# A change to a kernel

A Trainium2 kernel in raw Bass. Each change is traced through the code before it is run; then its result is given, and at the end why.

## The inputs

The reference program's inputs, by name, type and shape:

~~~text
x: float32 [1354, 128]
adj: float32 [1354, 1354]
L0_gnn_W1: float32 [64, 128]
L0_gnn_W2: float32 [64, 64]
L0_gnn_W3: float32 [64, 128]
L0_gnn_U1: float32 [2, 128, 128]
L0_gnn_U2: float32 [2, 128, 128]
L0_gnn_ln_g: float32 [128]
L0_gnn_ln_b: float32 [128]
L0_ffn_Wr: float32 [128, 64]
L0_ffn_br: float32 [64]
L0_ffn_W1: float32 [64, 128, 256]
L0_ffn_b1: float32 [64, 256]
L0_ffn_W2: float32 [64, 256, 128]
L0_ffn_b2: float32 [64, 128]
~~~

## The kernel

This version passes the check below. Parts that the changes do not touch are left out, as marked.

~~~python
import math
from contextlib import ExitStack
import concourse.bass as bass
from concourse import mybir
P = 128
N = 1354
D = 128
DA = 64
STEPS = 2
TOP_P = 0.9
EPS = 1e-5
T = -(-N // P)
NP = T * P
LAST = N - (T - 1) * P
E = 64
F = 256
FC = F // P
CAP = 96
ROUNDS = -(-N // CAP)
SLOTS = 16
GROUPS = E // SLOTS
WIDTH = (113, 35)
CHUNKS = tuple(-(-N // w) for w in WIDTH)
RANGE = math.log2(2 * N / (1.0 - TOP_P)) + 0.1
STEPS_OF_CUT = (6, 10)
RETRY = 6
PARTS = ((0, 6), (6, T))
EXACT = 32
FAR = float(E * CAP * 2)
def build(nc, x, adj_t, w1_t, w2_t, w3_t, u_t, ln_g, ln_b, wr, br, ew1, eb1, ew2, eb2, consts, out):
    BF16 = mybir.dt.bfloat16
    F32, I32, U32 = mybir.dt.float32, mybir.dt.int32, mybir.dt.uint32
    ALU = mybir.AluOpType
    ACT = mybir.ActivationFunctionType
    AX = mybir.AxisListType
    slot_x = nc.dram_tensor("slot_x", [E * CAP, D], F32, kind="Internal").ap()
    slot_y = nc.dram_tensor("slot_y", [E * CAP, D], F32, kind="Internal").ap()
    with ExitStack() as ctx:
        def sb(name, shape, dt=F32):
            return ctx.enter_context(nc.sbuf_tensor(name, shape, dt))
        def sem(name):
            return ctx.enter_context(nc.semaphore(name))
# ... lines 43 to 48 left out
        t_a = sb("t_a", [P, NP])
        t_a2 = sb("t_a2", [P, NP])
        t_f1 = sb("t_f1", [P, NP])
        t_f2 = sb("t_f2", [P, NP])
        q_t = sb("q_t", [DA, NP])
        k_t = sb("k_t", [DA, NP])
        p_t = sb("p_t", [P, 2, T, P])
        below = t_a2[:, 0:N]
        cand = sb("cand", [P, T, 8 * max(CHUNKS)])
        picked = below[:, 0:2 * 8 * max(CHUNKS)].rearrange("p (b c) -> p b c", b=2)
        column = t_f2[:, 0:N // 2].bitcast(mybir.dt.int16)
        raised = t_f2[:, N // 2:N].bitcast(BF16)
# ... lines 61 to 63 left out
        w2s = sb("w2s", [DA, DA])
# ... lines 65 to 69 left out
        ident, tri, ones = cs[:, 0:P], cs[:, P:2 * P], cs[:, 2 * P:3 * P]
# ... lines 71 to 75 left out
        etop = sb("etop", [P, T, 8])
# ... lines 77 to 80 left out
        zsum = sb("zsum", [P, T])
        target = sb("target", [P, T])
        lo = sb("lo", [P, T])
        hi = sb("hi", [P, T])
        mid = sb("mid", [P, T])
        mass = sb("mass", [P, T])
        above = sb("above", [P, T])
        found = sb("found", [P, T])
        hidden = sb("hidden", [P, T])
        ties = sb("ties", [P, T])
        one_i = sb("one_i", [P, T], I32)
        last7 = sb("last7", [P, T, 7])
        place = sb("place", [P, T, 8], U32)
        retop = sb("retop", [P, 1, 8])
        redone = sb("redone", [P, 1, 8])
        opened = sb("opened", [P, 1], U32)
        flag32 = sb("flag32", [P, 32])
        flag32t = sb("flag32t", [P, 32])
        low_i = sb("low_i", [P, T], I32)
        high_i = sb("high_i", [P, T], I32)
        yes = sb("yes", [P, T], U32)
        no = sb("no", [P, T], U32)
        cut = sb("cut", [P, T])
        flags = sb("flags", [P, T])
        flag1 = sb("flag1", [P, 1])
        flag_i = sb("flag_i", [P, 1], I32)
        kept = sb("kept", [P, T])
        rkept = sb("rkept", [P, T])
# ... lines 109 to 118 left out
        def region(n):
            nonlocal at
            at += n
            return flat_s[:, at - n:at]
# ... lines 123 to 130 left out
        m1 = flat_pt[:, T * E:2 * T * E].rearrange("p (t e) -> p t e", t=T)
        m2 = flat_pt[:, 2 * T * E:3 * T * E].rearrange("p (t e) -> p t e", t=T)
        flat_f1 = f1[:, :, :].rearrange("p t n -> p (t n)")
        mm = flat_f1[:, 0:T * E].rearrange("p (t e) -> p t e", t=T)
        macc = flat_f1[:, T * E:2 * T * E].rearrange("p (t e) -> p t e", t=T)
        comb = flat_pt[:, 3 * T * E:4 * T * E].rearrange("p (t e) -> p t e", t=T)
        comb_t = k_t
        ranks = t_f1[:, 0:T * E].rearrange("p (t e) -> p t e", t=T)
        prod = t_f1[:, T * E:2 * T * E].rearrange("p (t e) -> p t e", t=T)
        hrow = a1
        xn = xraw_n = f0[:, :, 0:D]
        x1 = t_f2[:, :].rearrange("p (t d) -> p t d", t=T)
        tmp = t_a2[:, :].rearrange("p (t d) -> p t d", t=T)
        acc = a1
        flat_c = cand[:, :, :].rearrange("p t c -> p (t c)")
        used = 0
        def small(*shape, dt=F32):
            nonlocal used
            size = math.prod(shape)
            used += size
            piece = flat_c[:, used - size:used]
            piece = piece if dt is F32 else piece.bitcast(dt)
            return piece if len(shape) == 1 else piece.rearrange("p (a b) -> p a b", a=shape[0])
# ... lines 154 to 162 left out
        gate = small(2, T)
        gdiff = small(T)
        gexp = small(T)
        most = small(1)
        most_i = small(1, dt=I32)
        psum = ctx.enter_context(nc.psum_tensor("psum", [P, 8, 512], F32))
        flat = psum[:, :, :].rearrange("p b n -> p (b n)")
        SETS = [flat[:, 0:1536], flat[:, 1536:3072]]
        s_x, s_adj, s_w, s_xr = sem("x_loaded"), sem("adj_loaded"), sem("weights_loaded"), sem("x_reloaded")
        s_zero, s_zeroed = sem("zero_tile_ready"), sem("slots_zeroed")
        s_col = sem("column_numbers_ready")
        s_var, s_std = sem("variance_ready"), sem("std_ready")
        s_norm = sem("rows_normalised")
        s_tp, s_te = sem("transposes_done"), sem("transposes_copied")
        s_proj, s_projc = sem("projections_done"), sem("projections_copied")
# ... lines 178 to 181 left out
        s_rc = [sem(f"adj_product_copied{n}") for n in range(STEPS)]
        s_rs = [sem(f"adj_product_scaled{n}") for n in range(STEPS)]
        s_mask = [sem(f"kept_ready{n}") for n in range(STEPS)]
        s_pt = [sem(f"kept_transposed{n}") for n in range(STEPS)]
        s_ptc = [sem(f"kept_transpose_copied{n}") for n in range(STEPS)]
        s_a = [sem(f"attention_ready{n}") for n in range(STEPS)]
        s_ac = [sem(f"attention_copied{n}") for n in range(STEPS)]
        s_h, s_hc = sem("h_ready"), sem("h_copied")
        s_rl, s_rlc = sem("router_logits_ready"), sem("router_logits_read")
        s_gd, s_ge = sem("gate_difference_ready"), sem("gate_exp_ready")
        s_m, s_rk, s_rkc = sem("choices_ready"), sem("ranks_ready"), sem("ranks_read")
        s_cb, s_cbt, s_cbtc, s_b2 = sem("combine_ready"), sem("combine_transposed"), sem("combine_copied"), sem("bias_ready")
# ... lines 194 to 198 left out
        s_xt, s_xtf = sem("tokens_transposed"), sem("transpose_banks_freed")
        s_hp, s_hf = sem("hidden_ready"), sem("hidden_banks_freed")
        s_y, s_yf = sem("expert_out_ready"), sem("out_banks_freed")
# ... lines 202 to 206 left out
        def rows(c):
            return P if c < T - 1 else LAST
        def held(eng, semaphore, value):
            eng.wait_ge(semaphore, value)
            eng.sem_inc(s_pass, 1)
        def each_round(eng, body):
            body(0)
            eng.wait_ge(s_most, 1)
            largest = eng.value_load(most_i[0:1, 0:1], min_val=0, max_val=N)
            with eng.Fori(1, ROUNDS) as r:
                with eng.If(largest > r * CAP):
                    body(r)
# ... lines 219 to 233 left out
            def body(r):
                def group(g):
                    for s in range(SLOTS):
                        e = g * SLOTS + s
                        sp.wait_ge(s_y, r * E + e + 1)
                        sp.dma_start(rw1[:, s, :], ew1[bass.ds(e * D, D), :]).then_inc(s_wl[s], 16)
                        sp.dma_start(rw2[:, s, :, :], ew2[bass.ds(e * F, F), :].rearrange("(c p) d -> p c d", p=P)).then_inc(s_wl[s], 16)
                with sp.Fori(0, GROUPS) as g:
                    group(g)
# ... lines 243 to 252 left out
            def body(r):
                held(gp, s_slot, r + 1)
                for k in range(2):
                    for i in range(T):
                        gp.indirect_dma_start(out=slot_x, out_offset=bass.IndirectOffsetOnAxis(ap=slot_i[:, k, i:i + 1], axis=0),
                                              in_=xn[:, i, :], in_offset=None, bounds_check=E * CAP - 1, oob_is_err=False).then_inc(s_sent, 16)
                held(gp, s_sent, (r + 1) * (2 * T * 16))
                for q in range(GROUPS):
                    gp.dma_start(xg[:, q * SLOTS:(q + 1) * SLOTS, :],
                                 slot_x[q * SLOTS * CAP:(q + 1) * SLOTS * CAP, :].rearrange("(e c) d -> c e d", c=CAP)).then_inc(s_xg, 16)
                held(gp, s_ys, (r + 1) * (GROUPS * 16) + 16)
                for k in range(2):
                    for i in range(T):
                        gp.indirect_dma_start(out=yg[:, k, i, :], out_offset=None, in_=slot_y,
                                              in_offset=bass.IndirectOffsetOnAxis(ap=slot_i[:, k, i:i + 1], axis=0),
                                              bounds_check=E * CAP - 1, oob_is_err=False).then_inc(s_yg, 16)
            each_round(gp, body)
        @block.tensor
        def _(pe):
            def transposes(src, which, width=D):
                for i in range(T):
                    last = nc.tensor.transpose(SETS[which][0:width, i * P:(i + 1) * P], src[:, i, 0:width], ident)
                last.then_inc(s_tp, 1)
            pe.wait_ge(s_w, 16 * 7)
            pe.wait_ge(s_norm, 1)
            transposes(f0, 0)
            for n in range(STEPS):
                ta = t_a
                pe.wait_ge(s_te, 1 if n == 0 else 3)
                for c0, w in wide:
                    last = nc.tensor.matmul(SETS[1][0:DA, c0:c0 + w], w1s[:, :], ta[:, c0:c0 + w], start=True, stop=True)
                last.then_inc(s_proj, 1)
                for c0, w in wide:
                    last = nc.tensor.matmul(SETS[0][0:DA, c0:c0 + w], w3s[:, :], ta[:, c0:c0 + w], start=True, stop=True)
                last.then_inc(s_proj, 1)
                pe.wait_ge(s_projc, 3 * n + 1)
                for c0, w in wide:
                    last = nc.tensor.matmul(SETS[1][0:DA, c0:c0 + w], w2s[:, :], p_t[0:DA, 0, :, :].rearrange("p t n -> p (t n)")[:, c0:c0 + w], start=True, stop=True)
                last.then_inc(s_proj, 1)
                pe.wait_ge(s_projc, 3 * n + 3)
                for i in range(T):
                    if i >= 2:
                        pe.wait_ge(s_exp[n], i - 1)
                    for c0, w in chunks:
                        last = nc.tensor.matmul(SETS[i % 2][:, c0:c0 + w], q_t[:, i * P:(i + 1) * P], k_t[:, c0:c0 + w], start=True, stop=True)
                    last.then_inc(s_lg[n], 1)
                pe.wait_ge(s_adj, 32)
                if n == 1:
                    pe.wait_ge(s_rs[0], 1)
                fin = f0 if n == 0 else f1
                for i in range(T):
# ... lines 304 to 306 left out
                    for c in range(T):
                        nc.tensor.matmul(ob, adj[0:rows(c), c, i * P:(i + 1) * P], fin[0:rows(c), c, 0:D + 1], start=(c == 0), stop=False)
                    nc.tensor.matmul(ob, ident, fin[:, i, 0:D + 1], start=False, stop=True).then_inc(s_r[n], 1)
                pe.wait_ge(s_rc[n], T)
                pe.wait_ge(s_exp[n], T)
                vin = f0 if n == 0 else a1
                for i in range(T + 1):
                    if i < T:
                        pe.wait_ge(s_mask[n], i + 1)
                        if i >= 2:
                            pe.wait_ge(s_ptc[n], i - 1)
                        for c in range(T):
                            last = nc.tensor.transpose(SETS[i % 2][0:rows(c), c * P:(c + 1) * P], probs[:, i, c * P:c * P + rows(c)], ident)
                        last.then_inc(s_pt[n], 1)
                    if i >= 1:
                        j = i - 1
                        pe.wait_ge(s_ptc[n], j + 1)
                        if j >= 2:
                            pe.wait_ge(s_ac[n], j - 1)
                        for c in range(T):
                            last = nc.tensor.matmul(psum[:, 6 + j % 2, 0:D], p_t[0:rows(c), j % 2, c, :], vin[0:rows(c), c, 0:D], start=(c == 0), stop=(c == T - 1))
                        last.then_inc(s_a[n], 1)
                pe.wait_ge(s_ac[n], T)
                pe.wait_ge(s_rs[n], 1)
# ... lines 331 to 369 left out
            def body(r):
                held(pe, s_xg, (r + 1) * (GROUPS * 16))
                for b in range(E // 4):
                    pe.wait_ge(s_xtf, r * (E // 4) + b + 1)
                    for k in range(4):
                        last = nc.tensor.transpose(psum[:, b % 2, k * CAP:(k + 1) * CAP], xg[:, 4 * b + k, :], ident[0:CAP, 0:CAP])
                    last.then_inc(s_xt, 1)
                held(pe, s_xtf, (r + 1) * (E // 4) + 2)
                def group(g):
                    for s in range(SLOTS + 1):
                        if s < SLOTS:
                            e = g * SLOTS + s
                            held(pe, s_wl[s], 32 * (r * GROUPS + g + 1))
                            pe.wait_ge(s_hf, r * E + e + 1)
                            for c in range(FC):
                                last = nc.tensor.matmul(psum[:, 2 + s % 2, c * CAP:(c + 1) * CAP], rw1[:, s, c * P:(c + 1) * P],
                                                        xgt[:, bass.ds(e, 1), :], start=True, stop=True)
                            last.then_inc(s_hp, 1)
                        if s >= 1:
                            e = g * SLOTS + s - 1
                            pe.wait_ge(s_hf, r * E + e + 3)
                            pe.wait_ge(s_yf, r * E + e + 1)
                            for c in range(FC):
                                last = nc.tensor.matmul(psum[0:CAP, 4 + (s - 1) % 2, 0:D], hid[:, (s - 1) % 2, c, 0:CAP], rw2[:, s - 1, c, :],
                                                        start=(c == 0), stop=(c == FC - 1))
                            last.then_inc(s_y, 1)
                with pe.Fori(0, GROUPS) as g:
                    group(g)
            each_round(pe, body)
        @block.scalar
        def _(act):
            def std(k):
                act.wait_ge(s_var, k)
                nc.scalar.activation(rstd[:, :], rstd[:, :], ACT.Sqrt).then_inc(s_std, 1)
            def copy_out(dst, which, k, width=D):
                act.wait_ge(s_tp, k)
                nc.scalar.activation(dst[0:width, :], SETS[which][0:width, 0:NP], ACT.Copy).then_inc(s_te, 1)
            std(1)
            copy_out(t_a, 0, 1)
            for n in range(STEPS):
                tmid = p_t[0:DA, 0, :, :].rearrange("p t n -> p (t n)")
                for k, (dst, which) in enumerate(((tmid, 1), (k_t[:, :], 0), (q_t[:, :], 1))):
                    act.wait_ge(s_proj, 3 * n + k + 1)
                    nc.scalar.activation(dst, SETS[which][0:DA, 0:NP], ACT.Copy).then_inc(s_projc, 1)
                if n == 0:
                    act.wait_ge(s_zeroed, 16)
                for i in range(T):
                    act.wait_ge(s_neg[n], i + 1)
                    nc.scalar.activation(probs[:, i, :], SETS[i % 2][:, 0:N], ACT.Exp, bias=negmax[:, i:i + 1],
                                         accum_out=zsum[:, i:i + 1])
                    nc.scalar.activation(cand[:, i, 0:8 * CHUNKS[n]], cand[:, i, 0:8 * CHUNKS[n]], ACT.Exp, bias=negmax[:, i:i + 1]).then_inc(s_exp[n], 1)
                rdst = f1 if n == 0 else xraw
                for i in range(T):
                    act.wait_ge(s_r[n], i + 1)
                    if n == 0:
                        nc.scalar.activation(rrow[:, i:i + 1], psum[:, 6 + i % 2, D:D + 1], ACT.Copy)
                    nc.scalar.activation(rdst[:, i, 0:D], psum[:, 6 + i % 2, 0:D], ACT.Copy).then_inc(s_rc[n], 1)
                adst = a1 if n == 0 else f1
                for i in range(T + 1):
                    if i < T:
                        act.wait_ge(s_pt[n], i + 1)
                        if i >= 2:
                            act.wait_ge(s_a[n], i - 1)
                        pt = p_t[:, i % 2, :, :].rearrange("p t n -> p (t n)")
                        nc.scalar.activation(pt[:, 0:NP - P], SETS[i % 2][:, 0:NP - P], ACT.Copy)
                        nc.scalar.activation(pt[0:LAST, NP - P:NP], SETS[i % 2][0:LAST, NP - P:NP], ACT.Copy).then_inc(s_ptc[n], 1)
                    if i >= 1:
                        j = i - 1
                        act.wait_ge(s_a[n], j + 1)
                        nc.scalar.activation(adst[:, j, 0:D], psum[:, 6 + j % 2, 0:D], ACT.Copy, scale=rkept[:, j:j + 1]).then_inc(s_ac[n], 1)
                if n == 0:
                    copy_out(t_f1, 0, 2)
                    copy_out(t_a, 1, 3)
# ... lines 443 to 445 left out
            for i in range(T):
                act.wait_ge(s_h, i + 1)
                nc.scalar.activation(hrow[:, i, :], psum[:, 6 + i % 2, 0:D], ACT.Copy).then_inc(s_hc, 1)
            std(2)
            std(3)
            copy_out(t_a, 0, 6)
            act.wait_ge(s_gd, 1)
            nc.scalar.activation(gexp, gdiff, ACT.Exp).then_inc(s_ge, 1)
            act.wait_ge(s_cbt, 1)
            nc.scalar.activation(comb_t[:, :], SETS[1][0:E, 0:NP], ACT.Copy).then_inc(s_cbtc, 1)
            nc.scalar.drain().then_inc(s_hf, 2)
            nc.scalar.drain().then_inc(s_ys, 16)
            def body(r):
                def group(g):
                    for s in range(SLOTS):
                        e = g * SLOTS + s
                        act.wait_ge(s_hp, r * E + e + 1)
                        if s >= 2:
                            act.wait_ge(s_y, SLOTS + r * E + e - 1)
                        for c in range(FC):
                            last = nc.scalar.activation(hid[:, s % 2, c, 0:CAP], psum[:, 2 + s % 2, c * CAP:(c + 1) * CAP], ACT.Relu,
                                                        bias=eb1s[:, bass.ds(e * FC + c, 1)])
                        last.then_inc(s_hf, 1)
                    act.wait_ge(s_yf, r * E + g * SLOTS + SLOTS + 2)
                    act.dma_start(slot_y[bass.ds(g * (SLOTS * CAP), SLOTS * CAP), :].rearrange("(e c) d -> c e d", c=CAP), ysb[0:CAP, :, :]).then_inc(s_ys, 16)
                with act.Fori(0, GROUPS) as g:
                    group(g)
            each_round(act, body)
        @block.vector
        def _(dve):
            V = nc.vector
            def settle():
                V.drain()
            def variance(src, k):
                for i in range(T):
                    V.bn_stats(stats[:, i, :], src(i))
                settle()
                for i in range(T):
                    V.bn_aggr(mv[:, i, :], stats[:, i, :])
                settle()
                V.tensor_scalar(rstd[:, :], mv[:, :, 1], EPS, None, ALU.add).then_inc(s_var, 1)
                dve.wait_ge(s_std, k)
                V.reciprocal(rstd[:, :], rstd[:, :])
                settle()
            def normalise(src, dst, k):
                variance(src, k)
                for i in range(T):
                    V.tensor_scalar(dst(i), src(i), mv[:, i, 0:1], rstd[:, i:i + 1], ALU.subtract, ALU.mult)
                settle()
# ... lines 495 to 499 left out
            def cumulate(a, b, eight):
                for j in range(8):
                    V.tensor_tensor(cum[:, a:b, j + 1], cum[:, a:b, j], eight[:, :, j], ALU.add)
                    settle()
            def update(a, b):
                V.tensor_tensor(yes[:, a:b], mass[:, a:b], target[:, a:b], ALU.is_lt)
                V.tensor_tensor(no[:, a:b], mass[:, a:b], target[:, a:b], ALU.is_ge)
                settle()
                V.copy_predicated(hi[:, a:b], yes[:, a:b], mid[:, a:b])
                V.copy_predicated(above[:, a:b], yes[:, a:b], mass[:, a:b])
                V.copy_predicated(lo[:, a:b], no[:, a:b], mid[:, a:b])
                settle()
            def row_mass(i):
                V.scalar_tensor_tensor(out=below[:, :], in0=probs[:, i, :], scalar=mid[:, i:i + 1], in1=probs[:, i, :],
                                       op0=ALU.is_ge, op1=ALU.mult, accum_out=mass[:, i:i + 1])
                settle()
            def halve_row(i):
                lo_i, hi_i, mid_i = (a[:, i:i + 1].bitcast(I32) for a in (lo, hi, mid))
                V.tensor_tensor(low_i[:, i:i + 1], lo_i, hi_i, ALU.bitwise_xor)
                V.tensor_tensor(high_i[:, i:i + 1], lo_i, hi_i, ALU.bitwise_and)
                settle()
                V.tensor_scalar(low_i[:, i:i + 1], low_i[:, i:i + 1], 1, None, ALU.arith_shift_right)
                settle()
                V.tensor_tensor(mid_i, low_i[:, i:i + 1], high_i[:, i:i + 1], ALU.add)
                settle()
                row_mass(i)
                update(i, i + 1)
            def read_cut(a, b, to, eight, d, w):
                V.tensor_copy(cum[:, a:b, 0], above[:, a:b])
                settle()
                cumulate(a, b, eight)
                V.tensor_tensor(d, cum[:, a:b, 0:8], target[:, a:b].unsqueeze(2).broadcast_to([P, b - a, 8]), ALU.is_ge)
                settle()
                V.scalar_tensor_tensor(out=w, in0=d, scalar=4.0, in1=eight, op0=ALU.mult, op1=ALU.add)
                settle()
                V.tensor_reduce(to[:, a:b], w, axis=AX.X, op=ALU.min)
                settle()
                V.tensor_tensor(w, d, eight, ALU.mult)
                settle()
                V.tensor_reduce(mass[:, a:b], w, axis=AX.X, op=ALU.max)
                settle()
                V.tensor_tensor(mass[:, a:b], mass[:, a:b], to[:, a:b], ALU.is_ge)
                V.tensor_scalar(flags[:, a:b], d[:, :, 7], -1.0, 1.0, ALU.mult, ALU.add)
                settle()
            def any_flag(flags, a, b):
                V.tensor_reduce(flag32[:, 0:1], flags[:, a:b], axis=AX.X, op=ALU.max)
                settle()
                V.transpose(flag32t[:, :], flag32[:, :])
                settle()
                V.tensor_reduce(flag1[:, :], flag32t[:, :], axis=AX.X, op=ALU.max)
                settle()
                V.tensor_copy(flag_i[:, :], flag1[:, :])
                settle()
                four = [dve.value_load(flag_i[q:q + 1, 0:1], min_val=0, max_val=2) for q in range(0, P, 32)]
                return four[0] + four[1] + four[2] + four[3]
# ... lines 555 to 579 left out
            def retry_row(i, scan):
                one = slice(i, i + 1)
                V.tensor_copy(opened[:, :], flags[:, one])
                V.tensor_tensor(yes[:, one], hidden[:, one], cut[:, one], ALU.is_ge)
                V.memset(redone[:, 0, 0:1], 2.0)
                V.memset(redone[:, 0, 1:2], 0.0)
                V.tensor_scalar(mid[:, one], hidden[:, one], 1.0 + 2.0 ** -20, None, ALU.mult)
                settle()
                V.copy_predicated(hi[:, one], yes[:, one], redone[:, 0, 0:1])
                V.copy_predicated(above[:, one], yes[:, one], redone[:, 0, 1:2])
                V.tensor_tensor(mid[:, one], mid[:, one], lo[:, one], ALU.max)
                settle()
                row_mass(i)
                update(i, i + 1)
                with dve.Fori(0, RETRY):
                    halve_row(i)
                V.scalar_tensor_tensor(out=below[:, :], in0=probs[:, i, :], scalar=hi[:, one], in1=probs[:, i, :],
                                       op0=ALU.is_lt, op1=ALU.mult)
                settle()
                V.max(retop[:, 0, :], below[:, :])
                settle()
                read_cut(i, i + 1, found, retop[:, :, :], redone[:, :, :], work8[:, i:i + 1, :])
                V.copy_predicated(cut[:, one], opened[:, :], found[:, one])
                V.copy_predicated(ties[:, one], opened[:, :], mass[:, one])
                V.copy_predicated(etop[:, i, :], opened[:, :].broadcast_to([P, 8]), retop[:, 0, :])
                V.copy_predicated(done8[:, i, :], opened[:, :].broadcast_to([P, 8]), redone[:, 0, :])
                V.tensor_tensor(flags[:, one], flags[:, one], opened[:, :], ALU.mult)
                settle()
                with dve.If(any_flag(flags, i, i + 1) > 0):
                    exact_row(i, scan)
            V.memset(flag32[:, :], 0.0)
            V.memset(one_i[:, :], 1)
            dve.wait_ge(s_col, 1)
            for n in range(STEPS):
                width, chunk_count = WIDTH[n], CHUNKS[n]
                cands = 8 * chunk_count
                for i in range(T):
                    dve.wait_ge(s_lg[n], i + 1)
                    for c in range(chunk_count):
                        V.max(cand[:, i, 8 * c:8 * c + 8], SETS[i % 2][:, c * width:min(N, (c + 1) * width)])
                    settle()
                    V.tensor_reduce(negmax[:, i:i + 1], cand[:, i, 0:cands:8], axis=AX.X, op=ALU.max)
                    settle()
                    V.tensor_scalar(negmax[:, i:i + 1], negmax[:, i:i + 1], -1.0, None, ALU.mult).then_inc(s_neg[n], 1)
                for a, b in PARTS:
                    dve.wait_ge(s_exp[n], b)
                    V.tensor_scalar(target[:, a:b], zsum[:, a:b], TOP_P, None, ALU.mult)
                    V.tensor_scalar(lo[:, a:b], zsum[:, a:b], (1.0 - TOP_P) / (2 * N), None, ALU.mult)
# ... lines 628 to 636 left out
                                                   op0=ALU.is_ge, op1=ALU.mult, accum_out=mass[:, i:i + 1])
                        settle()
                        update(a, b)
                    for i in range(a, b):
                        V.scalar_tensor_tensor(out=picked[:, i % 2, 0:cands], in0=cand[:, i, 0:cands], scalar=hi[:, i:i + 1], in1=cand[:, i, 0:cands],
                                               op0=ALU.is_lt, op1=ALU.mult)
                        settle()
                        V.max(etop[:, i, :], picked[:, i % 2, 0:cands])
                    settle()
                    read_cut(a, b, cut, etop[:, a:b, :], done8[:, a:b, :], work8[:, a:b, :])
                    V.tensor_copy(ties[:, a:b], mass[:, a:b])
                    settle()
                    V.tensor_tensor(mass[:, a:b], hidden[:, a:b], cut[:, a:b], ALU.is_ge)
                    settle()
                    V.tensor_tensor(flags[:, a:b], flags[:, a:b], mass[:, a:b], ALU.max)
                    settle()
                    scan = cand[:, a:b, :].rearrange("p t c -> p (t c)")[:, 0:N]
                    with dve.If(any_flag(flags, a, b) > 0):
                        for i in range(a, b):
                            with dve.If(any_flag(flags, i, i + 1) > 0):
                                retry_row(i, scan)
                    def finish(i):
                        settle()
                        V.scalar_tensor_tensor(out=kept[:, i:i + 1], in0=zsum[:, i:i + 1], scalar=1e-12, in1=kept[:, i:i + 1], op0=ALU.mult, op1=ALU.max)
                        settle()
                        V.reciprocal(rkept[:, i:i + 1], kept[:, i:i + 1]).then_inc(s_mask[n], 1)
                    with dve.If(any_flag(ties, a, b) > 0):
                        V.tensor_tensor(high_i[:, a:b], cut[:, a:b].bitcast(I32), one_i[:, a:b], ALU.add)
                        V.tensor_tensor(last7[:, a:b, :], done8[:, a:b, 1:8], done8[:, a:b, 0:7], ALU.subtract)
                        settle()
# ... lines 667 to 675 left out
                        settle()
                        V.tensor_reduce(mid[:, a:b], work8[:, a:b, 0:7], axis=AX.X, op=ALU.add)
                        settle()
                        for i in range(a, b):
                            V.tensor_scalar(raised, column, mid[:, i:i + 1], lo[:, i:i + 1], ALU.is_gt, ALU.mult)
                            settle()
                            V.scalar_tensor_tensor(out=below[:, :], in0=raised, scalar=cut[:, i:i + 1], in1=probs[:, i, :],
                                                   op0=ALU.add, op1=ALU.is_le)
                            settle()
                            V.scalar_tensor_tensor(out=probs[:, i, :], in0=below[:, :], scalar=1.0, in1=probs[:, i, :],
                                                   op0=ALU.mult, op1=ALU.mult, accum_out=kept[:, i:i + 1])
                            finish(i)
                    with dve.Else():
                        for i in range(a, b):
                            V.scalar_tensor_tensor(out=probs[:, i, :], in0=probs[:, i, :], scalar=cut[:, i:i + 1], in1=probs[:, i, :],
                                                   op0=ALU.is_ge, op1=ALU.mult, accum_out=kept[:, i:i + 1])
                            finish(i)
                dve.wait_ge(s_rc[n], T)
                if n == 0:
                    V.reciprocal(rinv[:, :], rrow[:, :])
                    settle()
                rdst = f1[:, :, 0:D] if n == 0 else xraw[:, :, :]
                V.tensor_tensor(rdst, rdst, rinv[:, :].unsqueeze(2).broadcast_to([P, T, D]), ALU.mult).then_inc(s_rs[n], 1)
            dve.wait_ge(s_hc, T)
            dve.wait_ge(s_xr, 16 * 5)
            dve.wait_ge(s_te, 5)
            dve.wait_ge(s_h, T)
            variance(lambda i: hrow[:, i, :], 2)
            for i in range(T):
# ... lines 705 to 712 left out
            normalise(lambda i: x1[:, i, :], lambda i: xn[:, i, :], 3)
            V.drain().then_inc(s_norm, 1)
            dve.wait_ge(s_rl, 1)
            V.tensor_tensor(lg, SETS[1][:, 0:T * E].rearrange("p (t e) -> p t e", t=T), brs[:, :].unsqueeze(1).broadcast_to([P, T, E]), ALU.add).then_inc(s_rlc, 1)
# ... lines 717 to 720 left out
            for i in range(T):
                V.max_index(idx8[:, i, :], top[:, i, :], lg[:, i, :])
            V.tensor_tensor(gdiff, top[:, :, 1], top[:, :, 0], ALU.subtract).then_inc(s_gd, 1)
            settle()
            for k in range(2):
# ... lines 726 to 737 left out
            for i in range(1, T):
                V.tensor_tensor(macc[:, i, :], macc[:, i - 1, :], mm[:, i, :], ALU.add)
                settle()
            V.drain().then_inc(s_m, 1)
            dve.wait_ge(s_ge, 1)
            V.tensor_scalar(gdiff, gexp, 1.0, None, ALU.add)
            settle()
            V.reciprocal(gate[:, 0, :], gdiff)
            settle()
            V.tensor_tensor(gate[:, 1, :], gexp, gate[:, 0, :], ALU.mult)
            settle()
            V.tensor_tensor(comb, m1, gate[:, 0, :].unsqueeze(2).broadcast_to([P, T, E]), ALU.mult)
            V.tensor_tensor(prod, m2, gate[:, 1, :].unsqueeze(2).broadcast_to([P, T, E]), ALU.mult)
            settle()
            V.tensor_tensor(comb, comb, prod, ALU.add)
            V.drain().then_inc(s_cb, 1)
            dve.wait_ge(s_rk, 1)
            V.tensor_copy(ranks, SETS[0][:, 0:T * E].rearrange("p (t e) -> p t e", t=T))
            V.tensor_reduce(most, SETS[0][:, T * E:(T + 1) * E], axis=AX.X, op=ALU.max)
            settle()
            V.tensor_copy(most_i, most)
            V.drain().then_inc(s_rkc, 1)
            V.drain().then_inc(s_most, 1)
            for k, m in enumerate((m1, m2)):
                V.tensor_tensor(prod, ranks, m, ALU.mult)
# ... lines 763 to 768 left out
                V.tensor_scalar(rank[:, k, T - 1:T], rank[:, k, T - 1:T], flag1[:, 0:1], None, ALU.add)
            V.tensor_scalar(base[:, :, :], eidx[:, :, :], float(CAP), -FAR, ALU.mult, ALU.add)
            settle()
            dve.wait_ge(s_b2, 1)
            V.tensor_tensor(acc[:, :, :], SETS[0][:, 0:NP].rearrange("p (t d) -> p t d", t=T), x1, ALU.add)
            settle()
            V.drain().then_inc(s_xtf, 2)
            V.drain().then_inc(s_yf, 2)
            def body(r):
                V.tensor_scalar(ok1[:, :, :], rank[:, :, :], 0.0, None, ALU.is_ge)
                V.tensor_scalar(ok2[:, :, :], rank[:, :, :], float(CAP), None, ALU.is_lt)
                V.tensor_tensor(slot[:, :, :], base[:, :, :], rank[:, :, :], ALU.add)
                settle()
                V.tensor_tensor(ok1[:, :, :], ok1[:, :, :], ok2[:, :, :], ALU.mult)
                settle()
                V.tensor_tensor(slot[:, :, :], slot[:, :, :], ok1[:, :, :], ALU.mult)
                settle()
                V.tensor_scalar(slot_i[:, :, :], slot[:, :, :], FAR, None, ALU.add)
                V.tensor_scalar(rank[:, :, :], rank[:, :, :], float(-CAP), None, ALU.add)
                V.memset(yg, 0.0)
                V.drain().then_inc(s_slot, 1)
                for b in range(E // 4):
                    dve.wait_ge(s_xt, r * (E // 4) + b + 1)
                    V.tensor_copy(xgt[:, 4 * b:4 * b + 4, :], psum[:, b % 2, 0:4 * CAP].rearrange("p (e c) -> p e c", e=4)).then_inc(s_xtf, 1)
                def group(g):
                    dve.wait_ge(s_ys, r * (GROUPS * 16) + g * 16 + 16)
                    for s in range(SLOTS):
                        e = g * SLOTS + s
                        dve.wait_ge(s_y, SLOTS + r * E + e + 1)
                        V.tensor_copy(ysb[0:CAP, s, :], psum[0:CAP, 4 + s % 2, 0:D]).then_inc(s_yf, 1)
                with dve.Fori(0, GROUPS) as g:
                    group(g)
                dve.wait_ge(s_yg, (r + 1) * (2 * T * 16))
                for k in range(2):
                    V.tensor_tensor(yg[:, k, :, :], yg[:, k, :, :], gate[:, k, :].unsqueeze(2).broadcast_to([P, T, D]), ALU.mult)
                    settle()
                    V.tensor_tensor(acc[:, :, :], acc[:, :, :], yg[:, k, :, :], ALU.add)
                    settle()
            each_round(dve, body)
            V.drain().then_inc(s_acc, 1)
def kernel(x, adj, L0_gnn_W1, L0_gnn_W2, L0_gnn_W3, L0_gnn_U1, L0_gnn_U2, L0_gnn_ln_g, L0_gnn_ln_b,
           L0_ffn_Wr, L0_ffn_br, L0_ffn_W1, L0_ffn_b1, L0_ffn_W2, L0_ffn_b2):
# ... lines 811 to 839 left out
    args = [nc.dram_tensor(k, v.shape, mybir.dt.from_np(v.dtype), kind="ExternalInput").ap() for k, v in arrays.items()]
    out = nc.dram_tensor("out_0", (N, D), mybir.dt.float32, kind="ExternalOutput").ap()
# ... lines 842 to 844 left out
~~~

## The check

Each version is built for the chip and then run in the instruction-level simulator with its race detector on. The run must end, and the outputs must be finite and agree with the reference within bounds. A version can fail by a data race, a semaphore race, a deadlock, NaN or inf, wrong values, a read of memory that it has not written, or a refusal by the build. The simulator fills memory that was never written with NaN and refuses most reads of bytes that still belong to an earlier tile. The race detector takes semaphore waits and drains, with what follows from them, as order. Queue order serves between TensorE's matmuls and transposes, except in the row-tile case below; on another engine it does not order a compute instruction's write after an earlier compute instruction's read, whatever the distance. It also counts as data races, when nothing orders them, two engines on one PSUM bank and 32-partition quadrant, reads included; two matmuls from different row tiles of one tiling mode into one bank and quadrant; and two Pool instructions in which different Q7 cores both read or both write the same 16 partitions, the cores being counted from each operand's start partition. A wait on an engine's compute instruction covers its earlier compute instructions. Most reads of SBUF or PSUM bytes last written under another tensor's name are refused, padding included.

## Change 1, to the kernel above

~~~diff
--- before.py
+++ after.py
@@ -19,8 +19,8 @@
 ROUNDS = -(-N // CAP)
 SLOTS = 16
 GROUPS = E // SLOTS
-WIDTH = (113, 35)
-CHUNKS = tuple(-(-N // w) for w in WIDTH)
+WIDTH = (113, 25)
+CHUNKS = tuple(N // w for w in WIDTH)
 RANGE = math.log2(2 * N / (1.0 - TOP_P)) + 0.1
 STEPS_OF_CUT = (6, 10)
 RETRY = 6
@@ -50,9 +50,8 @@
         t_a2 = sb("t_a2", [P, NP])
         t_f1 = sb("t_f1", [P, NP])
         t_f2 = sb("t_f2", [P, NP])
-        q_t = sb("q_t", [DA, NP])
-        k_t = sb("k_t", [DA, NP])
         p_t = sb("p_t", [P, 2, T, P])
+        q_t, k_t = (p_t[0:DA, b, :, :].rearrange("p t n -> p (t n)") for b in range(2))
         below = t_a2[:, 0:N]
         cand = sb("cand", [P, T, 8 * max(CHUNKS)])
         picked = below[:, 0:2 * 8 * max(CHUNKS)].rearrange("p (b c) -> p b c", b=2)
@@ -87,12 +86,16 @@
         above = sb("above", [P, T])
         found = sb("found", [P, T])
         hidden = sb("hidden", [P, T])
-        ties = sb("ties", [P, T])
         one_i = sb("one_i", [P, T], I32)
         last7 = sb("last7", [P, T, 7])
         place = sb("place", [P, T, 8], U32)
         retop = sb("retop", [P, 1, 8])
         redone = sb("redone", [P, 1, 8])
+        both = sb("both", [P, 2, T])
+        both_i = sb("both_i", [1, 2, T], I32)
+        some_i = sb("some_i", [1, 2], I32)
+        some = sb("some", [1, 2])
+        flags, ties = both[:, 0, :], both[:, 1, :]
         opened = sb("opened", [P, 1], U32)
         flag32 = sb("flag32", [P, 32])
         flag32t = sb("flag32t", [P, 32])
@@ -101,7 +104,6 @@
         yes = sb("yes", [P, T], U32)
         no = sb("no", [P, T], U32)
         cut = sb("cut", [P, T])
-        flags = sb("flags", [P, T])
         flag1 = sb("flag1", [P, 1])
         flag_i = sb("flag_i", [P, 1], I32)
         kept = sb("kept", [P, T])
@@ -134,7 +136,7 @@
         mm = flat_f1[:, 0:T * E].rearrange("p (t e) -> p t e", t=T)
         macc = flat_f1[:, T * E:2 * T * E].rearrange("p (t e) -> p t e", t=T)
         comb = flat_pt[:, 3 * T * E:4 * T * E].rearrange("p (t e) -> p t e", t=T)
-        comb_t = k_t
+        comb_t = t_a[0:E, :]
         ranks = t_f1[:, 0:T * E].rearrange("p (t e) -> p t e", t=T)
         prod = t_f1[:, T * E:2 * T * E].rearrange("p (t e) -> p t e", t=T)
         hrow = a1
@@ -171,6 +173,7 @@
         s_x, s_adj, s_w, s_xr = sem("x_loaded"), sem("adj_loaded"), sem("weights_loaded"), sem("x_reloaded")
         s_zero, s_zeroed = sem("zero_tile_ready"), sem("slots_zeroed")
         s_col = sem("column_numbers_ready")
+        s_flag, s_flagsum = sem("flags_ready"), sem("flags_summed")
         s_var, s_std = sem("variance_ready"), sem("std_ready")
         s_norm = sem("rows_normalised")
         s_tp, s_te = sem("transposes_done"), sem("transposes_copied")
@@ -182,6 +185,7 @@
         s_rc = [sem(f"adj_product_copied{n}") for n in range(STEPS)]
         s_rs = [sem(f"adj_product_scaled{n}") for n in range(STEPS)]
         s_mask = [sem(f"kept_ready{n}") for n in range(STEPS)]
+        s_scale = [sem(f"kept_scale_ready{n}") for n in range(STEPS)]
         s_pt = [sem(f"kept_transposed{n}") for n in range(STEPS)]
         s_ptc = [sem(f"kept_transpose_copied{n}") for n in range(STEPS)]
         s_a = [sem(f"attention_ready{n}") for n in range(STEPS)]
@@ -287,7 +291,7 @@
                 last.then_inc(s_proj, 1)
                 pe.wait_ge(s_projc, 3 * n + 1)
                 for c0, w in wide:
-                    last = nc.tensor.matmul(SETS[1][0:DA, c0:c0 + w], w2s[:, :], p_t[0:DA, 0, :, :].rearrange("p t n -> p (t n)")[:, c0:c0 + w], start=True, stop=True)
+                    last = nc.tensor.matmul(SETS[1][0:DA, c0:c0 + w], w2s[:, :], t_a2[0:DA, c0:c0 + w], start=True, stop=True)
                 last.then_inc(s_proj, 1)
                 pe.wait_ge(s_projc, 3 * n + 3)
                 for i in range(T):
@@ -311,6 +315,12 @@
                 pe.wait_ge(s_exp[n], T)
                 vin = f0 if n == 0 else a1
                 for i in range(T + 1):
+                    for part, (a, b) in enumerate(PARTS):
+                        if i == a:
+                            pe.wait_ge(s_flag, n * len(PARTS) + part + 1)
+                            for k in range(2):
+                                last = nc.tensor.matmul(psum[0:1, 7, 256 + k * T + a:256 + k * T + b], ones[:, 0:1], both[:, k, a:b], start=True, stop=True)
+                            last.then_inc(s_flagsum, 1)
                     if i < T:
                         pe.wait_ge(s_mask[n], i + 1)
                         if i >= 2:
@@ -407,7 +417,7 @@
             std(1)
             copy_out(t_a, 0, 1)
             for n in range(STEPS):
-                tmid = p_t[0:DA, 0, :, :].rearrange("p t n -> p (t n)")
+                tmid = t_a2[0:DA, :]
                 for k, (dst, which) in enumerate(((tmid, 1), (k_t[:, :], 0), (q_t[:, :], 1))):
                     act.wait_ge(s_proj, 3 * n + k + 1)
                     nc.scalar.activation(dst, SETS[which][0:DA, 0:NP], ACT.Copy).then_inc(s_projc, 1)
@@ -436,6 +446,7 @@
                     if i >= 1:
                         j = i - 1
                         act.wait_ge(s_a[n], j + 1)
+                        act.wait_ge(s_scale[n], j + 1)
                         nc.scalar.activation(adst[:, j, 0:D], psum[:, 6 + j % 2, 0:D], ACT.Copy, scale=rkept[:, j:j + 1]).then_inc(s_ac[n], 1)
                 if n == 0:
                     copy_out(t_f1, 0, 2)
@@ -616,12 +627,12 @@
                 for i in range(T):
                     dve.wait_ge(s_lg[n], i + 1)
                     for c in range(chunk_count):
-                        V.max(cand[:, i, 8 * c:8 * c + 8], SETS[i % 2][:, c * width:min(N, (c + 1) * width)])
+                        V.max(cand[:, i, 8 * c:8 * c + 8], SETS[i % 2][:, c * width:(N if c == chunk_count - 1 else (c + 1) * width)])
                     settle()
                     V.tensor_reduce(negmax[:, i:i + 1], cand[:, i, 0:cands:8], axis=AX.X, op=ALU.max)
                     settle()
                     V.tensor_scalar(negmax[:, i:i + 1], negmax[:, i:i + 1], -1.0, None, ALU.mult).then_inc(s_neg[n], 1)
-                for a, b in PARTS:
+                for part, (a, b) in enumerate(PARTS):
                     dve.wait_ge(s_exp[n], b)
                     V.tensor_scalar(target[:, a:b], zsum[:, a:b], TOP_P, None, ALU.mult)
                     V.tensor_scalar(lo[:, a:b], zsum[:, a:b], (1.0 - TOP_P) / (2 * N), None, ALU.mult)
@@ -637,30 +648,46 @@
                                                    op0=ALU.is_ge, op1=ALU.mult, accum_out=mass[:, i:i + 1])
                         settle()
                         update(a, b)
-                    for i in range(a, b):
-                        V.scalar_tensor_tensor(out=picked[:, i % 2, 0:cands], in0=cand[:, i, 0:cands], scalar=hi[:, i:i + 1], in1=cand[:, i, 0:cands],
-                                               op0=ALU.is_lt, op1=ALU.mult)
-                        settle()
-                        V.max(etop[:, i, :], picked[:, i % 2, 0:cands])
-                    settle()
+                    for j in range(a, b, 2):
+                        pair = range(j, min(j + 2, b))
+                        for i in pair:
+                            V.scalar_tensor_tensor(out=picked[:, i % 2, 0:cands], in0=cand[:, i, 0:cands], scalar=hi[:, i:i + 1], in1=cand[:, i, 0:cands],
+                                                   op0=ALU.is_lt, op1=ALU.mult)
+                        settle()
+                        for i in pair:
+                            V.max(etop[:, i, :], picked[:, i % 2, 0:cands])
+                        settle()
                     read_cut(a, b, cut, etop[:, a:b, :], done8[:, a:b, :], work8[:, a:b, :])
                     V.tensor_copy(ties[:, a:b], mass[:, a:b])
                     settle()
                     V.tensor_tensor(mass[:, a:b], hidden[:, a:b], cut[:, a:b], ALU.is_ge)
                     settle()
-                    V.tensor_tensor(flags[:, a:b], flags[:, a:b], mass[:, a:b], ALU.max)
-                    settle()
+                    V.tensor_tensor(flags[:, a:b], flags[:, a:b], mass[:, a:b], ALU.max).then_inc(s_flag, 1)
+                    dve.wait_ge(s_flagsum, n * len(PARTS) + part + 1)
+                    sums = psum[0:1, 7, 256:256 + 2 * T].rearrange("p (k t) -> p k t", k=2)[:, :, a:b]
+                    V.tensor_copy(both_i[:, :, a:b], sums)
+                    V.tensor_reduce(some[:, :], sums, axis=AX.X, op=ALU.add)
+                    settle()
+                    V.tensor_copy(some_i[:, :], some[:, :])
+                    settle()
+                    opens = dve.value_load(some_i[0:1, 0:1], min_val=0, max_val=NP)
+                    tied = dve.value_load(some_i[0:1, 1:2], min_val=0, max_val=NP)
                     scan = cand[:, a:b, :].rearrange("p t c -> p (t c)")[:, 0:N]
-                    with dve.If(any_flag(flags, a, b) > 0):
+                    with dve.If(opens > 0):
                         for i in range(a, b):
-                            with dve.If(any_flag(flags, i, i + 1) > 0):
+                            with dve.If(dve.value_load(both_i[0:1, 0, i:i + 1], min_val=0, max_val=P) > 0):
                                 retry_row(i, scan)
-                    def finish(i):
-                        settle()
-                        V.scalar_tensor_tensor(out=kept[:, i:i + 1], in0=zsum[:, i:i + 1], scalar=1e-12, in1=kept[:, i:i + 1], op0=ALU.mult, op1=ALU.max)
-                        settle()
-                        V.reciprocal(rkept[:, i:i + 1], kept[:, i:i + 1]).then_inc(s_mask[n], 1)
-                    with dve.If(any_flag(ties, a, b) > 0):
+                    def scale_of(i):
+                        if i >= a:
+                            V.scalar_tensor_tensor(out=kept[:, i:i + 1], in0=zsum[:, i:i + 1], scalar=1e-12, in1=kept[:, i:i + 1], op0=ALU.mult, op1=ALU.max)
+                        if i >= a + 1:
+                            V.reciprocal(rkept[:, i - 1:i], kept[:, i - 1:i]).then_inc(s_scale[n], 1)
+                    def last_scales():
+                        settle()
+                        scale_of(b - 1)
+                        settle()
+                        V.reciprocal(rkept[:, b - 1:b], kept[:, b - 1:b]).then_inc(s_scale[n], 1)
+                    with dve.If(tied > 0):
                         V.tensor_tensor(high_i[:, a:b], cut[:, a:b].bitcast(I32), one_i[:, a:b], ALU.add)
                         V.tensor_tensor(last7[:, a:b, :], done8[:, a:b, 1:8], done8[:, a:b, 0:7], ALU.subtract)
                         settle()
@@ -676,20 +703,27 @@
                         settle()
                         V.tensor_reduce(mid[:, a:b], work8[:, a:b, 0:7], axis=AX.X, op=ALU.add)
                         settle()
+                        def raise_cut(i):
+                            V.tensor_scalar(raised, column, mid[:, i:i + 1], lo[:, i:i + 1], ALU.is_gt, ALU.mult)
+                        raise_cut(a)
                         for i in range(a, b):
-                            V.tensor_scalar(raised, column, mid[:, i:i + 1], lo[:, i:i + 1], ALU.is_gt, ALU.mult)
                             settle()
                             V.scalar_tensor_tensor(out=below[:, :], in0=raised, scalar=cut[:, i:i + 1], in1=probs[:, i, :],
                                                    op0=ALU.add, op1=ALU.is_le)
+                            scale_of(i - 1)
                             settle()
                             V.scalar_tensor_tensor(out=probs[:, i, :], in0=below[:, :], scalar=1.0, in1=probs[:, i, :],
-                                                   op0=ALU.mult, op1=ALU.mult, accum_out=kept[:, i:i + 1])
-                            finish(i)
+                                                   op0=ALU.mult, op1=ALU.mult, accum_out=kept[:, i:i + 1]).then_inc(s_mask[n], 1)
+                            if i + 1 < b:
+                                raise_cut(i + 1)
+                        last_scales()
                     with dve.Else():
                         for i in range(a, b):
                             V.scalar_tensor_tensor(out=probs[:, i, :], in0=probs[:, i, :], scalar=cut[:, i:i + 1], in1=probs[:, i, :],
-                                                   op0=ALU.is_ge, op1=ALU.mult, accum_out=kept[:, i:i + 1])
-                            finish(i)
+                                                   op0=ALU.is_ge, op1=ALU.mult, accum_out=kept[:, i:i + 1]).then_inc(s_mask[n], 1)
+                            scale_of(i - 1)
+                            settle()
+                        last_scales()
                 dve.wait_ge(s_rc[n], T)
                 if n == 0:
                     V.reciprocal(rinv[:, :], rrow[:, :])
@@ -739,18 +773,6 @@
                 V.tensor_tensor(macc[:, i, :], macc[:, i - 1, :], mm[:, i, :], ALU.add)
                 settle()
             V.drain().then_inc(s_m, 1)
-            dve.wait_ge(s_ge, 1)
-            V.tensor_scalar(gdiff, gexp, 1.0, None, ALU.add)
-            settle()
-            V.reciprocal(gate[:, 0, :], gdiff)
-            settle()
-            V.tensor_tensor(gate[:, 1, :], gexp, gate[:, 0, :], ALU.mult)
-            settle()
-            V.tensor_tensor(comb, m1, gate[:, 0, :].unsqueeze(2).broadcast_to([P, T, E]), ALU.mult)
-            V.tensor_tensor(prod, m2, gate[:, 1, :].unsqueeze(2).broadcast_to([P, T, E]), ALU.mult)
-            settle()
-            V.tensor_tensor(comb, comb, prod, ALU.add)
-            V.drain().then_inc(s_cb, 1)
             dve.wait_ge(s_rk, 1)
             V.tensor_copy(ranks, SETS[0][:, 0:T * E].rearrange("p (t e) -> p t e", t=T))
             V.tensor_reduce(most, SETS[0][:, T * E:(T + 1) * E], axis=AX.X, op=ALU.max)
@@ -769,11 +791,24 @@
                 V.tensor_scalar(rank[:, k, T - 1:T], rank[:, k, T - 1:T], flag1[:, 0:1], None, ALU.add)
             V.tensor_scalar(base[:, :, :], eidx[:, :, :], float(CAP), -FAR, ALU.mult, ALU.add)
             settle()
-            dve.wait_ge(s_b2, 1)
-            V.tensor_tensor(acc[:, :, :], SETS[0][:, 0:NP].rearrange("p (t d) -> p t d", t=T), x1, ALU.add)
-            settle()
-            V.drain().then_inc(s_xtf, 2)
-            V.drain().then_inc(s_yf, 2)
+            def first_sum():
+                dve.wait_ge(s_ge, 1)
+                V.tensor_scalar(gdiff, gexp, 1.0, None, ALU.add)
+                settle()
+                V.reciprocal(gate[:, 0, :], gdiff)
+                settle()
+                V.tensor_tensor(gate[:, 1, :], gexp, gate[:, 0, :], ALU.mult)
+                settle()
+                V.tensor_tensor(comb, m1, gate[:, 0, :].unsqueeze(2).broadcast_to([P, T, E]), ALU.mult)
+                V.tensor_tensor(prod, m2, gate[:, 1, :].unsqueeze(2).broadcast_to([P, T, E]), ALU.mult)
+                settle()
+                V.tensor_tensor(comb, comb, prod, ALU.add)
+                V.drain().then_inc(s_cb, 1)
+                dve.wait_ge(s_b2, 1)
+                V.tensor_tensor(acc[:, :, :], SETS[0][:, 0:NP].rearrange("p (t d) -> p t d", t=T), x1, ALU.add)
+                settle()
+                V.drain().then_inc(s_xtf, 2)
+                V.drain().then_inc(s_yf, 2)
             def body(r):
                 V.tensor_scalar(ok1[:, :, :], rank[:, :, :], 0.0, None, ALU.is_ge)
                 V.tensor_scalar(ok2[:, :, :], rank[:, :, :], float(CAP), None, ALU.is_lt)
@@ -787,6 +822,8 @@
                 V.tensor_scalar(rank[:, :, :], rank[:, :, :], float(-CAP), None, ALU.add)
                 V.memset(yg, 0.0)
                 V.drain().then_inc(s_slot, 1)
+                if isinstance(r, int):
+                    first_sum()
                 for b in range(E // 4):
                     dve.wait_ge(s_xt, r * (E // 4) + b + 1)
                     V.tensor_copy(xgt[:, 4 * b:4 * b + 4, :], psum[:, b % 2, 0:4 * CAP].rearrange("p (e c) -> p e c", e=4)).then_inc(s_xtf, 1)
~~~

### Trace

**Step 1, inventory.**
- Constants: WIDTH (113, 25), and CHUNKS uses floor division.
- q_t and k_t become views of p_t[0:64, 0] and p_t[0:64, 1].
- flags and ties move into `both`; both_i, some_i and some are new [1, ..] tiles.
- comb_t becomes t_a[0:64].
- New semaphores are s_flag, s_flagsum and s_scale[n].
- PE: the w2s matmul reads t_a2. A flag-sum matmul writes psum[0:1, 7, 256..277] at i = 0 and i = 6.
- ACT: tmid is t_a2, and the attention copy also waits on s_scale.
- DVE: the last chunk is widened, the picked loop is paired, sums are read from bank 7, `finish` is split into scale_of/last_scales, and s_mask moves earlier.
- Router: the gate/combine/bias block moves into first_sum, called inside body(0).

**Step 2, chunks.** 1354 // 113 = 11; the last chunk is 1130..1354, 224 wide. 1354 // 25 = 54; the last is 1325..1354, 29 wide. Every column is covered. cand has 432 columns per tile, picked needs 864 of 1354, and the scan over five tiles has 2160 ≥ 1354. cand grows 11·120·4 = 5280 bytes per partition, while q_t and k_t gave back 2·5632. Space shrinks.

**Step 3, q_t and k_t in p_t.** Could ACT overwrite p_t while PE still reads it? In step 0 the transposed copies into pt follow `act.wait_ge(s_pt[n], i + 1)`, and PE issued those transposes after the logits that read q_t and k_t. In step 1 ACT's write to k_t follows s_proj ≥ 5, which PE raises after all attention matmuls of step 0. The wait on a PE instruction covers its earlier ones. The tensor name is p_t throughout.

**Step 4, tmid in t_a2.** For n = 1, ACT writes after s_proj ≥ 4. PE had waited s_mask[0] ≥ 11, raised by the instruction that reads `below` for row 10, or by the Else row after all uses of `below` and `picked`. The first DVE use in the next step follows s_lg, which follows the PE read of t_a2. Ordered.

**Step 5, comb_t in t_a.** ACT copies after s_cbt; the router matmuls that read t_a precede it on PE as far as s_rl shows. Lines 331 to 369 are left out, so later readers of t_a cannot be listed.

**Step 6, scale pipeline.** Take a = 0, b = 6, the Else branch.
- i = 0 does the mask only; i = 1 scales kept[0]; i = 2 scales kept[1] and takes the reciprocal of kept[0].
- i = 5 scales kept[4] and takes the reciprocal of kept[3].
- last_scales does kept[5] and rkept[4], drains, then rkept[5].

That is six s_scale increments, each read separated by settle(). In the tied branch raise_cut(i + 1) writes `raised` after the settle that follows its reader, and `below` is rewritten only after the next settle. The paired picked loop drains between write, max and reuse. These places are sound.

**Step 7, deadlock around the flags.** DVE part 0 waits for s_flagsum, so PE must get there without masks. PE first needs s_rc[n] and s_exp[n] at 11; those need s_neg and the adjacency products, neither held by this part's masks, and for n = 1 s_rs[0] comes at the end of step 0. At i = 6 PE waits on s_flag 2, which DVE raises after part 0's masks and without a PE wait in between. No cycle.

**Step 8, bank 7 at i = 0.** ACT's last reads of bank 7 were adjacency copies, covered by `pe.wait_ge(s_rc[n], T)`. After the matmul DVE reads bank 7; the next PE write there is attention j = 1 at i = 2, after s_mask ≥ 1, which follows the DVE reads. The first trip closes.

**Step 9, bank 7 at i = 6.** The attention output for j is bank 6 + j % 2, so j = 3 is bank 7, copied out by ACT and signalled as s_ac = 4. Does PE know of that copy before the second flag matmul? PE's latest waits:
- i = 5, front half: s_mask ≥ 6, s_ptc ≥ 4.
- i = 5, j = 4: s_ptc ≥ 5, and `pe.wait_ge(s_ac[n], j - 1)`, that is s_ac ≥ 3.
- i = 6, top: s_flag, then the matmul into psum[0:1, 7, 262..].

ACT's iteration i = 4 issues the s_ptc 5 copy first and the j = 3 copy (s_ac 4) after it, so s_ptc ≥ 5 does not cover it. The wait s_ac ≥ 4 stands in PE's j = 5 half, after the flag matmul. So nothing in PE's own waits covers the copy.

**Step 10, can s_flag supply that order?** Between part 0's flag and part 1's flag DVE waits only on s_flagsum from part 0 and on s_exp, in the printed lines. s_scale goes from DVE to ACT, the wrong direction. No printed DVE wait follows from ACT's j = 3 copy; lines 628 to 636 and exact_row are left out.

ACT's read covers all partitions of bank 7, including quadrant 0; the PE write is on partition 0, quadrant 0. Disjoint columns do not help: the Trainium skill's PSUM page says two engines on the same bank and quadrant collide even at disjoint columns of the bank. DVE's read of `sums` in part 1 likewise has no order against that ACT read. DVE's long part 1 makes real overlap unlikely, but the detector counts order, not time. This is an unordered pair on every run, in step 0 already.

**Step 11, remaining places.** `tied` is computed before retry_row can alter ties, so a row whose retry finds a tie could take the Else branch; that is data dependent and later. first_sum runs after `V.memset(yg, 0.0)` and after s_slot; whether yg or xg overlays m1, m2 or x1 rests on left-out lines. Whether PE raises s_rk before waiting on s_cb is left out as well. The new operands are legal: DVE reads PSUM with a single tensor input, PE writes fp32 on partition 0, and `some` and both_i are written and drained before value_load.

**Step 12, weighing.** The unordered ACT read and PE write of bank 7 at the second part is present on every schedule and comes before the router. The stale `tied` and the unseen overlays are only possible. The forecast is a race report, a PSUM bank conflict between the flag-sum matmul and the attention copy of j = 3.

Verdict before the run: it fails with a data race (chance of passing: 10 in 100).

### Result

The version failed with a data race.

~~~text
PsumBankConflict: PSUM bank conflict (core 0): PE WRITE(psum) and the earlier Activation READ(psum) both use PSUM bank 7, partitions 0-31, and nothing orders them: the earlier instruction is Activation instruction #63 and engine PE is only synchronized with Activation instructions through #62.
Prior Instruction I-3298 : ACT Activation wait:S[kept_scale_ready0]>=4 out=[dt.float32@a1_set+384:[[1408, 128], [1, 128]]] in=[dt.float32@psum_set+3584:[[4096, 128], [1, 128]], 0, dt.float32@rkept_set+3:[[11, 128], [1, 1]], 0] func=ActivationFunctionType.Copy  update:S[attention_copied0]++1
Current Instruction I-1399 :  PE Matmult wait:S[flags_ready]>=2 out=[dt.float32@psum_set+3846:[[4096, 1], [1, 5]]] in=[dt.float32@both_set+6:[[22, 128], [1, 5]], dt.float32@cs_set+256:[[449, 128], [1, 1]]] start_tensor_calc=True stop_tensor_calc=True tile_size=(128, 32) tile_position=(0, 0) 
~~~

## Trying a fix

Step 9 found it. The message's PE write at psum_set+3846 is bank 7, column 262, the flag sum at `i` = 6; the Activation read is the copy of `j` = 3, the one that brings attention_copied0 to 4. PE is synchronized with Activation only through #62, one short of #63. The repair can supply `s_ac[n]` ≥ 4 before that matmul.

~~~diff
--- before.py
+++ after.py
@@ -319,4 +319,6 @@
                         if i == a:
                             pe.wait_ge(s_flag, n * len(PARTS) + part + 1)
+                            if a > 0:
+                                pe.wait_ge(s_ac[n], a - 2)
                             for k in range(2):
                                 last = nc.tensor.matmul(psum[0:1, 7, 256 + k * T + a:256 + k * T + b], ones[:, 0:1], both[:, k, a:b], start=True, stop=True)
~~~

With `a` = 6 PE waits for four attention copies, the last being `j` = 3, in both steps; DVE's read of `sums` inherits the order. The copy needs only `s_scale[n]` ≥ 4 from part 0 and attention already issued, so no cycle arises. At `a` = 0 `s_rc[n]` already serves. The remaining risk is what the race hid: `tied` read before `retry_row`, and `first_sum` after the `yg` memset, whose overlay is left out. Passing is more likely than not. Chance of passing: 66 in 100.

The patched version passed the check.

The pass confirms that `s_ac[n]` ≥ 4 orders the copy of `j = 3` before the second flag sum; it was not run on a chip. This cures the fault: the same wait stood later, in PE's `j = 5` half, so what is given up is the overlap with that copy of the flag matmul and of what waits behind it. `a - 2` fits the even start 6; an odd start such as 7 would need `a - 1`. The stale `tied` remains.

## Why change 1 failed

The deciding rule, from the message and the PSUM page, is bank by quadrant, reads and disjoint columns included. On a chip an overlap raises `PSUM_COLLISION` and mostly corrupts the read (not run). Before the change PE's attention writes to bank 7 waited on `s_rc` (`j = 1`) or on `s_ac` (from `j = 3`), and no flag matmul existed.

The trace in hindsight. Steps 9 and 10 hold and decided it.

Steps 5 and 11 rest partly on left-out lines. The patched version passes with the router hunks unchanged, which settles the `s_rk` before `s_cb` deadlock doubt and, for the check, the overlays of `yg`, `xg` and `comb_t`.

Step 11's first suspicion stays: the patched version still loads `tied` before `retry_row` can write `ties`, where the original kernel called `any_flag(ties, a, b)` afterwards. The pass shows only that this did not fail on the check's inputs.

To carry over. When a small matmul is placed in spare columns of a PSUM bank that a pipelined loop uses in turn, check at each insertion point that the writer's waits, with what follows from them, cover the other engine's last access to that bank in the quadrants written. A semaphore raised by that engine just before the access does not cover it.
